# A change to a kernel

A Trainium2 kernel in raw Bass. Each change is traced through the code before it is run; then its result is given, and at the end why.

## The inputs

From the reference program:

~~~python
kernel_name = 'mk_xattn_ffn_d1_seqx_r4_7cec41'
~~~

The reference program's inputs, by name, type and shape:

~~~text
x: float32 [32, 256, 256]
ctx_1024: float32 [32, 77, 256]
mask_BxS2_bk0: bool [32, 77]
L0_xattn_ln_x_g: float32 [256]
L0_xattn_ln_x_b: float32 [256]
L0_xattn_ln_l_g: float32 [256]
L0_xattn_ln_l_b: float32 [256]
L0_xattn_q_gamma: float32 [64]
L0_xattn_k_gamma: float32 [64]
L0_xattn_W_q: float32 [256, 256]
L0_xattn_W_kv: float32 [256, 512]
L0_xattn_W_out: float32 [256, 256]
L0_xattn_b_out: float32 [256]
L0_ffn_gate_weight: float32 [8, 256]
L0_ffn_gate_bias: float32 [8]
L0_ffn_up_weights: float32 [8, 128, 256]
L0_ffn_down_weights: float32 [8, 256, 128]
L0_ffn_shared_up_weight: float32 [512, 256]
L0_ffn_shared_down_weight: float32 [256, 512]
~~~

## The kernel

This version passes the check below. Parts that the changes do not touch are left out, as marked.

~~~python
from contextlib import ExitStack
import concourse.bass as bass
from concourse import mybir
F32 = mybir.dt.float32
F32R = mybir.dt.float32r
U8 = mybir.dt.uint8
ALU = mybir.AluOpType
ACT = mybir.ActivationFunctionType
AX_X = mybir.AxisListType.X
LN_EPS = 1e-5
RMS_EPS = 1e-8
MASKED = 3.0e38
ROUTED_SCALE = 2.5
DMA = 16
def build(nc, x, ctx_in, mask, g_x, b_x, g_l, b_l, q_gamma, k_gamma, w_q, w_kv, w_out, b_out,
          gate_t, gate_bias, up_t, down_t, out):
    B, S, D = x.shape
    C = ctx_in.shape[1]
    P = 128
    DH = q_gamma.shape[0]
    H = D // DH
    T = S // P
    FT = D // P
    KEYS = S + C
    CH = 3
    KC = KEYS // CH
    KPAD = KEYS + KEYS % 2
    E = gate_t.shape[1]
    F = up_t.shape[1] // P
    FS = F - E
    PAIRS = F // 2
    SP_PAIRS = FS // 2
    U = T * H
    G = E // 4
    assert KC * CH == KEYS and KC <= P and D == 256 and S == 256 and 2 * DH == P and FS == 4
    ACC = 1 + 2 * E
    with ExitStack() as stack:
        def sb(name, shape, dt=F32):
            return stack.enter_context(nc.sbuf_tensor(name, shape, dt))
        def sem(name):
            return stack.enter_context(nc.semaphore(name))
        ident = sb("ident", [P, P])
# ... lines 43 to 49 left out
        gam_qk = sb("gam_qk", [P, 1])
# ... lines 51 to 80 left out
        k_scale = sb("k_scale", [KC, CH * H])
        k_rms = sb("k_rms", [KC, CH, D])
        v_sb = sb("v_sb", [KC, CH, D])
        k_hi, k_lo = sb("k_hi", [P, FT, KPAD], F32R), sb("k_lo", [P, FT, KPAD], F32R)
# ... lines 85 to 90 left out
        PT_RING = 3
# ... lines 92 to 127 left out
        HID_RING = 3
# ... lines 129 to 132 left out
        attn_ps = stack.enter_context(nc.psum_tensor("attn_ps", [P, 4, 512], F32))
        up_ps = stack.enter_context(nc.psum_tensor("up_ps", [P, 2, 512], F32))
        down_ps = stack.enter_context(nc.psum_tensor("down_ps", [P, 2, 512], F32))
# ... lines 136 to 148 left out
        k_sq_done, v_done, k_hi_done = sem("k_sq_done"), sem("v_done"), sem("k_hi_done")
# ... lines 150 to 154 left out
        k_sum_done, k_norm_done, k_rms_done, k_lo_done = sem("k_sum_done"), sem("k_norm_done"), sem("k_rms_done"), sem("k_lo_done")
        masked_done, neg_max_done = sem("masked_done"), sem("neg_max_done")
        row_inv_done, attn_done, at_lo_done, x1_done = sem("row_inv_done"), sem("attn_done"), sem("at_lo_done"), sem("x1_done")
        ln2_step, var2_done, x2_hat_done, x2_lo_done = sem("ln2_step"), sem("var2_done"), sem("x2_hat_done"), sem("x2_lo_done")
        logits_done, router_step = sem("logits_done"), sem("router_step")
        hid_hi_done, acc_done = sem("hid_hi_done"), sem("acc_done")
        rstd1_done, ln_lo_done, x_res_done = sem("rstd1_done"), sem("ln_lo_done"), sem("x_res_done")
        q_scale_done, k_scale_done, rstd2_done, hid_lo_done = sem("q_scale_done"), sem("k_scale_done"), sem("rstd2_done"), sem("hid_lo_done")
        PARTS = (slice(1, 3), slice(0, 1))
        K_ORDER = (1, 0, 2)
        LN1_STEPS = 2 * (T + 1)
        LN2_STEPS = 2 * T
        ROUTER_STEPS = 23
        block = stack.enter_context(nc.Block())
        def steps(eng, step):
            step(0, False, True)
            step(1, True, True)
            with eng.Fori(2, B - 1) as b:
                step(b, True, True)
            step(B - 1, True, False)
        @block.sync
        def _(sp):
            def load(b, first):
                if not first:
                    sp.wait_ge(x_hat_done, b)
                    sp.wait_ge(x_res_done, b)
                    sp.wait_ge(mask_done, b)
                sp.dma_start(x_in[:], x[b].rearrange("(t p) d -> p t d", p=P)).then_inc(x_loaded, DMA)
                sp.dma_start(c_in[:], ctx_in[b]).then_inc(c_loaded, DMA)
                sp.dma_start(mask_in[:], mask[b].partition_broadcast(P)).then_inc(mask_loaded, DMA)
            def store(b):
                sp.wait_ge(acc_done, b * ACC + ACC)
                sp.dma_start(out[b].rearrange("(t p) d -> p t d", p=P), acc[:]).then_inc(stored, DMA)
# ... lines 188 to 195 left out
            def step(b, experts, following):
                if following and not (isinstance(b, int) and b == 0):
                    load(b + 1, False)
                if experts:
                    store(b - 1)
# ... lines 201 to 204 left out
        def _(pe):
            def split_product(out_ap, stationary, moving, first, last):
                (s_hi, s_lo), (m_hi, m_lo) = stationary, moving
                nc.tensor.matmul(out_ap, s_hi, m_hi, start=first, stop=False)
                nc.tensor.matmul(out_ap, s_hi, m_lo, start=False, stop=False)
                return nc.tensor.matmul(out_ap, s_lo, m_hi, start=False, stop=last)
            def transpose_ln(b, experts):
                pe.wait_ge(x_hat_done, b + 1)
                if not (isinstance(b, int) and b == 0) and not experts:
                    pe.wait_ge(q_lo_done, b)
                    pe.wait_ge(q_norm_done, b)
                for ft in range(FT):
                    if experts:
                        pe.wait_ge(relu_done, (b - 2) * PAIRS + PAIRS - 1 + ft)
                    for t in range(T):
                        nc.tensor.transpose(up_ps[:, ft, t * P:(t + 1) * P], x_hat[:, t, ft * P:(ft + 1) * P], ident[:])
                    nc.tensor.transpose(up_ps[:, ft, S:KEYS], c_hat[:, ft * P:(ft + 1) * P],
                                        ident[0:C, 0:C]).then_inc(lnt_ps, 1)
            def project_q(b):
                for ft in range(FT):
                    for k in range(FT):
                        cols = slice(ft * P, (ft + 1) * P)
                        last = split_product(up_ps[:, 0, ft * S:(ft + 1) * S],
                                             (w_hi[:, k, cols], w_lo[:, k, cols]),
                                             (ln_hi[:, k, 0:S], ln_lo[:, k, 0:S]), k == 0, k == FT - 1)
                last.then_inc(q_ps, 1)
            def project_kv(b, c):
                if c == 1:
                    pe.wait_ge(ln_hi_done, (b + 1) * FT)
                    pe.wait_ge(ln_lo_done, (b + 1) * FT)
                if not (isinstance(b, int) and b == 0):
                    pe.wait_ge(pt_done, b * U - {1: 2, 2: 1, 0: 0}[c])
                rows = slice(c * KC, (c + 1) * KC)
                for k in range(FT):
                    last = split_product(attn_ps[0:KC, c, :], (ln_hi[:, k, rows], ln_lo[:, k, rows]),
                                         (w_hi[:, k, D:3 * D], w_lo[:, k, D:3 * D]), k == 0, k == FT - 1)
                last.then_inc(kv_ps, 1)
            def sum_q_squares(b, first):
                pe.wait_ge(q_sq_done, b + 1)
                if first:
                    pe.wait_ge(head_sel_done, 1)
                for t in range(T):
                    for ft in range(FT):
                        last = nc.tensor.matmul(up_ps[:, 1, t * H + 2 * ft:t * H + 2 * ft + 2],
                                                q_sq[:, ft, t * P:(t + 1) * P], head_sel[:], start=True, stop=True)
                last.then_inc(qn_ps, 1)
            def transpose_k(b):
                pe.wait_ge(v_done, b + 1)
                for i, c in enumerate(K_ORDER):
                    pe.wait_ge(k_rms_done, b * CH + max(i + 1, 2))
                    for ft in range(FT):
                        last = nc.tensor.transpose(attn_ps[:, ft, c * KC:(c + 1) * KC],
                                                   k_rms[:, c, ft * P:(ft + 1) * P], ident[0:KC, 0:KC])
                        if i == CH - 1:
                            last.then_inc(kt_ps, 1)
            def scores(b, u):
                t, h = divmod(u, H)
                if u < 2:
                    pe.wait_ge(k_hi_done, b * FT + u + 1)
                    pe.wait_ge(k_lo_done, b * FT + u + 1)
                elif u >= 3:
                    pe.wait_ge(masked_done, b * U + u - 2)
                ft, rows = h // 2, slice((h % 2) * DH, (h % 2 + 1) * DH)
                cols = slice(t * P, (t + 1) * P)
                split_product(attn_ps[:, u % 3, 0:KPAD], (q_hi[rows, ft, cols], q_lo[rows, ft, cols]),
                              (k_hi[rows, ft, :], k_lo[rows, ft, :]), True, True).then_inc(score_ps, 1)
            def transpose_probs(b, u):
                pe.wait_ge(prob_done, b * U + u + 1)
                if u < 3:
                    pe.wait_ge(masked_done, b * U + 6 + u)
                else:
                    pe.wait_ge(pt_done, b * U + u - 2)
                for c in range(CH):
                    last = nc.tensor.transpose(attn_ps[0:KC, (u + 2) % 3, c * P:(c + 1) * P],
                                               probs[:, u, c * KC:(c + 1) * KC], ident[:])
                last.then_inc(pt_ps, 1)
            def probs_times_v(b, u, first):
                if u == 0:
                    if not first:
                        pe.wait_ge(x2_lo_done, b)
                        pe.wait_ge(logits_done, b)
                pe.wait_ge(pt_done, b * U + u + 1)
                h = u % H
                for c in range(CH):
                    last = nc.tensor.matmul(attn_ps[:, 3, u * DH:(u + 1) * DH],
                                            probs_t[:, u % PT_RING, c * P:(c + 1) * P],
                                            v_sb[:, c, h * DH:(h + 1) * DH], start=(c == 0), stop=(c == CH - 1))
                last.then_inc(pv_ps, 1)
            def transpose_attn(b, following):
                pe.wait_ge(attn_done, b + 1)
                if following:
                    pe.wait_ge(ln_full_done, (b + 2) * FT)
                else:
                    pe.wait_ge(relu_done, b * PAIRS)
                for t in range(T):
                    for ft in range(FT):
                        last = nc.tensor.transpose(up_ps[:, 1, ft * S + t * P:ft * S + (t + 1) * P],
                                                   attn[:, t * H + 2 * ft:t * H + 2 * ft + 2, :], ident[:])
                last.then_inc(at_ps, 1)
            def project_out(b):
                pe.wait_ge(at_hi_done, b + 1)
                pe.wait_ge(at_lo_done, b + 1)
                for t in range(T):
                    for k in range(FT):
                        cols = slice(t * P, (t + 1) * P)
                        last = split_product(attn_ps[:, 3, t * D:(t + 1) * D], (at_hi[:, k, cols], at_lo[:, k, cols]),
                                             (w_hi[:, k, 3 * D:4 * D], w_lo[:, k, 3 * D:4 * D]), k == 0, k == FT - 1)
                last.then_inc(out_ps, 1)
            def transpose_x2(b):
                pe.wait_ge(x2_hat_done, b + 1)
                for t in range(T):
                    for ft in range(FT):
                        last = nc.tensor.transpose(attn_ps[:, 3, ft * S + t * P:ft * S + (t + 1) * P],
                                                   x2_hat[:, t, ft * P:(ft + 1) * P], ident[:])
                last.then_inc(x2t_ps, 1)
            def router(b):
                pe.wait_ge(x2_hi_done, b + 1)
                pe.wait_ge(x2_lo_done, b + 1)
                for t in range(T):
                    for k in range(FT):
                        rows = slice(t * P, (t + 1) * P)
                        nc.tensor.matmul(attn_ps[:, 3, 2 * t * E:2 * (t + 1) * E], x2_hi[:, k, rows],
                                         gate_parts[:, k, :], start=k == 0, stop=False)
                        last = nc.tensor.matmul(attn_ps[:, 3, 2 * t * E:(2 * t + 1) * E], x2_lo[:, k, rows],
                                                gate_parts[:, k, 0:E], start=False, stop=k == FT - 1)
                last.then_inc(logit_ps, 1)
            def up(b, p, first, following=True):
                if first and p == 0:
                    pe.wait_ge(w_lo_done, 3)
# ... lines 334 to 348 left out
            def hidden(f, t):
                cols = slice((f % 2) * S + t * P, (f % 2) * S + (t + 1) * P)
                slot = (f // 2) % HID_RING
                return hid_hi[:, slot, cols], hid_lo[:, slot, cols]
            def down_shared(b, t, first):
                if t == 0:
                    pe.wait_ge(hid_hi_done, b * PAIRS + SP_PAIRS)
                    pe.wait_ge(hid_lo_done, b * PAIRS + SP_PAIRS)
                    if not first:
                        pe.wait_ge(acc_done, b * ACC)
                for f in range(FS):
                    last = split_product(down_ps[:, 0, t * D:(t + 1) * D], hidden(f, t),
                                         (down_hi[:, f, :], down_lo[:, f, :]), f == 0, f == FS - 1)
                if t == T - 1:
                    last.then_inc(down_done, 1)
            def down_expert(b, e, first):
                f = FS + e
                pe.wait_ge(hid_hi_done, b * PAIRS + f // 2 + 1)
                pe.wait_ge(hid_lo_done, b * PAIRS + f // 2 + 1)
                if e > 0:
                    pe.wait_ge(acc_done, b * ACC + 2 * e - 1)
                elif not first:
                    pe.wait_ge(acc_done, b * ACC - 2)
                for t in range(T):
                    last = split_product(down_ps[:, (e + 1) % 2, t * D:(t + 1) * D], hidden(f, t),
                                         (down_hi[:, f, :], down_lo[:, f, :]), True, True)
                last.then_inc(down_done, 1)
            def step(b, experts, following):
                first = isinstance(b, int) and b == 0
                f, f_first = (b - 1, isinstance(b, int) and b == 1)
                def ffn(what, n):
                    if experts:
                        if what == "up":
                            up(f, n, f_first)
                        elif what == "shared":
                            down_shared(f, n, f_first)
                        else:
                            down_expert(f, n, f_first)
# ... lines 387 to 418 left out
                ffn("up", 5)
                probs_times_v(b, 4, first)
                ffn("down", 3)
                if following:
                    transpose_ln(b + 1, experts)
                probs_times_v(b, 5, first)
                transpose_probs(b, 6)
                ffn("down", 4)
                transpose_probs(b, 7)
                probs_times_v(b, 6, first)
                probs_times_v(b, 7, first)
                if following:
                    project_kv(b + 1, 1)
                transpose_attn(b, following)
                if following:
                    project_kv(b + 1, 2)
                ffn("down", 5)
                project_out(b)
                if following:
                    project_kv(b + 1, 0)
                    project_q(b + 1)
                ffn("down", 6)
                ffn("down", 7)
                transpose_x2(b)
            pe.wait_ge(consts, 1)
            transpose_ln(0, False)
# ... lines 445 to 466 left out
        def _(act):
            def split_hi(n, dst, src):
                nc.scalar.activation(dst, src, ACT.Copy).then_inc(w_hi_done, 1)
            def ln_full(b, first):
                if not first:
                    act.wait_ge(ln_hi_done, b * FT)
                    act.wait_ge(ln_lo_done, b * FT)
                for ft in range(FT):
                    act.wait_ge(lnt_ps, b * FT + ft + 1)
                    for k, cols in enumerate((slice(0, S), slice(S, KEYS))):
                        last = nc.scalar.activation(ln_t[:, ft, cols], up_ps[:, ft, cols], ACT.Identity,
                                                    bias=ln_b[:, k, ft:ft + 1], scale=ln_g[:, k, ft:ft + 1])
                    last.then_inc(ln_full_done, 1)
            def q_out(b, first):
                act.wait_ge(q_ps, b + 1)
                if not first:
                    act.wait_ge(score_ps, b * U)
                    act.wait_ge(qn_ps, b)
                qv = up_ps[:, 0, :].rearrange("p (f s) -> p f s", f=FT)
                nc.scalar.activation(q_hi[:], qv, ACT.Copy).then_inc(q_hi_done, 1)
                nc.scalar.activation(q_sq[:], qv, ACT.Square).then_inc(q_sq_done, 1)
            def k_squares(b, part, first):
                act.wait_ge(kv_ps, b * CH + 2 + part)
                if not first:
                    act.wait_ge(k_sum_done, b * 2)
                nc.scalar.activation(k_sq[:, PARTS[part], :], attn_ps[0:KC, PARTS[part], 0:D],
                                     ACT.Square).then_inc(k_sq_done, 1)
            def v_out(b, first):
                if not first:
                    act.wait_ge(pv_ps, b * U)
                nc.scalar.activation(v_sb[:], attn_ps[0:KC, 0:CH, D:2 * D], ACT.Copy).then_inc(v_done, 1)
            def k_high(b, first):
                for ft in range(FT):
                    act.wait_ge(kt_ps, b * FT + ft + 1)
                    if not first:
                        act.wait_ge(score_ps, b * U)
                    nc.scalar.activation(k_hi[:, ft, 0:KEYS], attn_ps[:, ft, 0:KEYS], ACT.Copy,
                                         scale=gam_qk[:]).then_inc(k_hi_done, 1)
            def softmax(b, u, first):
                act.wait_ge(neg_max_done, b * T + u // H + 1)
                if not first:
                    act.wait_ge(pt_ps, b * U - U + u + 1)
                    act.wait_ge(row_inv_done, b)
                nc.scalar.activation(probs[:, u, :], masked[:, u, :], ACT.Exp, bias=neg_max[:, u:u + 1],
                                     scale=q_scale[:, u:u + 1], accum_out=row_sum[:, u:u + 1]).then_inc(prob_done, 1)
            def pt_out(b, u, first):
                act.wait_ge(pt_ps, b * U + u + 1)
                if not first or u >= PT_RING:
                    act.wait_ge(pv_ps, b * U + u + 1 - PT_RING)
                nc.scalar.activation(probs_t[:, u % PT_RING, :], attn_ps[0:KC, (u + 2) % 3, 0:CH * P],
                                     ACT.Copy).then_inc(pt_done, 1)
            def attn_high(b, first):
                act.wait_ge(at_ps, b + 1)
                if not first:
                    act.wait_ge(out_ps, b)
                nc.scalar.activation(at_hi[:], up_ps[:, 1, :].rearrange("p (f s) -> p f s", f=FT),
                                     ACT.Copy).then_inc(at_hi_done, 1)
            def x2_high(b, first):
                act.wait_ge(x2t_ps, b + 1)
                if not first:
                    act.wait_ge(up_done, b * PAIRS)
                nc.scalar.activation(x2_hi[:], attn_ps[:, 3, :].rearrange("p (f s) -> p f s", f=FT),
                                     ACT.Copy).then_inc(x2_hi_done, 1)
            def router_exp(b, first):
                act.wait_ge(logits_done, b + 1)
                if not first:
                    act.wait_ge(router_step, (b - 1) * ROUTER_STEPS + 1)
                nc.scalar.activation(exp_neg[:], logits[:], ACT.Exp, scale=-1.0).then_inc(exp_neg_done, 1)
            def hidden(b, p, first):
                act.wait_ge(up_done, b * PAIRS + p + 1)
                nc.scalar.activation(relu_sb[:, p % 2, :], up_ps[:, p % 2, :], ACT.Relu).then_inc(relu_done, 1)
                act.wait_ge(relu_done, b * PAIRS + p + 1)
                if not first or p >= 2:
                    act.wait_ge(hid_hi_done, b * PAIRS + p - 1)
                    act.wait_ge(hid_lo_done, b * PAIRS + p - 1)
                nc.scalar.activation(relu2[:, p % 2, :], relu_sb[:, p % 2, :], ACT.Square).then_inc(relu2_done, 1)
            def step(b, experts, following):
# ... lines 544 to 558 left out
                for u in range(4):
                    softmax(b, u, first)
                pt_out(b, 0, first)
                ffn(3)
                pt_out(b, 1, first)
                softmax(b, 4, first)
                pt_out(b, 2, first)
                softmax(b, 5, first)
                ffn(4)
                softmax(b, 6, first)
                softmax(b, 7, first)
                pt_out(b, 3, first)
                pt_out(b, 4, first)
                pt_out(b, 5, first)
                ffn(5)
                if following:
                    ln_full(b + 1, False)
                pt_out(b, 6, first)
                pt_out(b, 7, first)
                attn_high(b, first)
                if following:
                    k_squares(b + 1, 0, False)
                    k_squares(b + 1, 1, False)
                    v_out(b + 1, False)
                    q_out(b + 1, False)
                x2_high(b, first)
            act.wait_ge(weights_in, 4 * DMA)
            nc.scalar.activation(gate_parts[:, :, 0:E], gate_stage[:], ACT.Copy)
            split_hi(0, w_hi[:], w_stage[:])
            act.wait_ge(vectors_in, 10 * DMA)
            ln_full(0, True)
            k_squares(0, 0, True)
            k_squares(0, 1, True)
            v_out(0, True)
            q_out(0, True)
            steps(act, step)
            hidden(B - 1, 0, False)
            router_exp(B - 1, False)
            for p in range(1, PAIRS):
                hidden(B - 1, p, False)
        @block.vector
        def _(dve):
            def carry():
                nc.vector.memset(carrier[:], 0.0)
            def layer_norm1(b, first):
# ... lines 604 to 612 left out
                dve.wait_ge(ln1_step, k + T + 1)
                nc.vector.tensor_scalar(mask_row[:, S:KEYS], mask_in[:], -1.0, MASKED, ALU.add, ALU.mult).then_inc(mask_done, 1)
                if first:
                    dve.wait_ge(zeroed, 1)
# ... lines 617 to 622 left out
                nc.vector.tensor_scalar(var1[:, 0:T], mv1[:, 0:T, 1], 1.0 + LN_EPS, LN_EPS * LN_EPS, ALU.mult, ALU.add)
                nc.vector.tensor_scalar(var1[0:C, T:T + 1], mv1[0:C, T, 1:2], LN_EPS, None, ALU.add).then_inc(var1_done, 1)
            def normalize1(b, first):
                dve.wait_ge(rstd1_done, b + 1)
                if not first:
                    dve.wait_ge(lnt_ps, b * FT)
                for t in range(T):
                    nc.vector.tensor_scalar(x_hat[:, t, :], x_in[:, t, :], mv1[:, t, 0:1], rstd1[:, t:t + 1],
                                            ALU.subtract, ALU.mult)
                nc.vector.tensor_scalar(c_hat[:], c_in[:], mv1[0:C, T, 0:1], rstd1[0:C, T:T + 1],
                                        ALU.subtract, ALU.mult).then_inc(x_hat_done, 1)
            def ln_high(b, first):
                if not first:
                    dve.wait_ge(q_ps, b)
                for ft in range(FT):
                    dve.wait_ge(ln_full_done, b * FT + ft + 1)
                    nc.vector.tensor_copy(ln_hi[:, ft, :], ln_t[:, ft, :]).then_inc(ln_hi_done, 1)
            def q_low(b):
                dve.wait_ge(q_hi_done, b + 1)
                dve.wait_ge(q_sq_done, b + 1)
                nc.vector.tensor_tensor(q_lo[:], up_ps[:, 0, :].rearrange("p (f s) -> p f s", f=FT), q_hi[:],
                                        ALU.subtract).then_inc(q_lo_done, 1)
            def q_norms(b, first):
                dve.wait_ge(qn_ps, b + 1)
                if not first:
                    dve.wait_ge(q_scale_done, b)
                nc.vector.tensor_scalar(q_norm[:], up_ps[:, 1, 0:U], DH * RMS_EPS * RMS_EPS, None,
                                        ALU.max).then_inc(q_norm_done, 1)
            def k_norms(b, part, first):
                cs = PARTS[part]
                cols = slice(cs.start * H, cs.stop * H)
                dve.wait_ge(k_sq_done, b * 2 + part + 1)
                nc.vector.tensor_reduce(k_sum[:, cols], k_sq[:, cs, :].rearrange("p c (h d) -> p (c h) d", d=DH), AX_X,
                                        ALU.add).then_inc(k_sum_done, 1)
                dve.wait_ge(k_sum_done, b * 2 + part + 1)
                if not first:
                    dve.wait_ge(k_scale_done, b * 2)
                nc.vector.tensor_scalar(k_norm[:, cols], k_sum[:, cols], 1.0 / DH, RMS_EPS * RMS_EPS, ALU.mult,
                                        ALU.max).then_inc(k_norm_done, 1)
            def k_normalize(b, c, first):
                dve.wait_ge(k_scale_done, b * 2 + (2 if c == 0 else 1))
                dve.wait_ge(v_done, b + 1)
                if not first:
                    dve.wait_ge(kt_ps, b * FT)
                nc.vector.tensor_tensor(
                    k_rms[:, c, :].rearrange("p (h d) -> p h d", d=DH),
                    attn_ps[0:KC, c, 0:D].rearrange("p (h d) -> p h d", d=DH),
                    k_scale[:, c * H:(c + 1) * H].unsqueeze(2).to_broadcast([KC, H, DH]),
                    ALU.mult).then_inc(k_rms_done, 1)
            def k_low(b, ft):
                dve.wait_ge(k_hi_done, b * FT + ft + 1)
                nc.vector.scalar_tensor_tensor(k_lo[:, ft, 0:KEYS], attn_ps[:, ft, 0:KEYS], gam_qk[:],
                                               k_hi[:, ft, 0:KEYS], ALU.mult, ALU.subtract).then_inc(k_lo_done, 1)
            def mask_scores(b, u, first):
                if u % 2 == 0:
                    dve.wait_ge(score_ps, b * U + u + 2)
                    if not first:
                        dve.wait_ge(prob_done, b * U - U + u + 2)
                    if u == 0:
                        dve.wait_ge(mask_done, b + 1)
                    carry()
                nc.vector.tensor_tensor_reduce(masked[:, u, :], attn_ps[:, u % 3, 0:KEYS], mask_row[:], 1.0, -MASKED,
                                               ALU.add, ALU.max, row_max[:, u:u + 1]).then_inc(masked_done, 1)
            def negate_max(b, t):
                cols = slice(t * H, (t + 1) * H)
                dve.wait_ge(masked_done, b * U + (t + 1) * H)
                dve.wait_ge(q_scale_done, b + 1)
                nc.vector.scalar_tensor_tensor(neg_max[:, cols], row_max[:, cols], -1.0, q_scale[:, cols],
                                               ALU.mult, ALU.mult).then_inc(neg_max_done, 1)
            def invert_sums(b):
                dve.wait_ge(prob_done, b * U + U)
                nc.vector.reciprocal(row_inv[:], row_sum[:]).then_inc(row_inv_done, 1)
            def attn_out(b, first):
                dve.wait_ge(row_inv_done, b + 1)
                dve.wait_ge(pv_ps, b * U + U)
                if not first:
                    dve.wait_ge(at_ps, b)
                nc.vector.tensor_tensor(attn[:], attn_ps[:, 3, :].rearrange("p (u d) -> p u d", d=DH),
                                        row_inv[:].unsqueeze(2).to_broadcast([P, U, DH]), ALU.mult).then_inc(attn_done, 1)
            def attn_low(b):
                dve.wait_ge(at_hi_done, b + 1)
                nc.vector.tensor_tensor(at_lo[:], up_ps[:, 1, :].rearrange("p (f s) -> p f s", f=FT), at_hi[:],
                                        ALU.subtract).then_inc(at_lo_done, 1)
            def layer_norm2(b, first):
                k = b * LN2_STEPS
                dve.wait_ge(out_ps, b + 1)
                dve.wait_ge(x_res_done, b + 1)
                nc.vector.tensor_tensor(x1[:], attn_ps[:, 3, :].rearrange("p (t d) -> p t d", d=D), x_res[:],
                                        ALU.add).then_inc(x1_done, 1)
                dve.wait_ge(x1_done, b + 1)
                for t in range(T):
                    nc.vector.bn_stats(stats2[:, t, :], x1[:, t, :]).then_inc(ln2_step, 1)
                dve.wait_ge(ln2_step, k + T)
                carry()
                for t in range(T):
                    nc.vector.bn_aggr(mv2[:, t, :], stats2[:, t, :]).then_inc(ln2_step, 1)
                dve.wait_ge(ln2_step, k + LN2_STEPS)
                if not first:
                    dve.wait_ge(rstd2_done, b)
                nc.vector.tensor_scalar(var2[:], mv2[:, :, 1], LN_EPS, None, ALU.add).then_inc(var2_done, 1)
            def normalize2(b, first):
                dve.wait_ge(rstd2_done, b + 1)
                if not first:
                    dve.wait_ge(x2t_ps, b)
                for t in range(T):
                    last = nc.vector.tensor_scalar(x2_hat[:, t, :], x1[:, t, :], mv2[:, t, 0:1], rstd2[:, t:t + 1],
                                                   ALU.subtract, ALU.mult)
                last.then_inc(x2_hat_done, 1)
            def x2_low(b):
                dve.wait_ge(x2_hi_done, b + 1)
                nc.vector.tensor_tensor(x2_lo[:], attn_ps[:, 3, :].rearrange("p (f s) -> p f s", f=FT), x2_hi[:],
                                        ALU.subtract).then_inc(x2_lo_done, 1)
            def route(b, *levels):
                for level in levels:
                    route_level(b, level)
            def route_level(b, level):
# ... lines 739 to 795 left out
                elif level == 16:
                    nc.vector.tensor_scalar(pick_eps[:], pick_sum[:], 1e-20, None, ALU.add).then_inc(router_step, 1)
                elif level == 17:
                    nc.vector.reciprocal(pick_inv[:], pick_eps[:]).then_inc(router_step, 1)
                elif level == 18:
                    nc.vector.scalar_tensor_tensor(route_w[:], picked[:], ROUTED_SCALE,
                                                   pick_inv[:].unsqueeze(2).to_broadcast([P, T, E]),
                                                   ALU.mult, ALU.mult).then_inc(router_step, 1)
            def hidden_high(b, p, first):
                dve.wait_ge(relu2_done, b * PAIRS + p + 1)
                used = {0: -4, 1: -2, 2: 0, 3: 1, 4: 1, 5: 3}[p]
                if p >= HID_RING or not first:
                    dve.wait_ge(down_done, b * (E + 1) + used)
                nc.vector.tensor_copy(hid_hi[:, p % HID_RING, :], relu2[:, p % 2, :]).then_inc(hid_hi_done, 1)
            def add_shared(b, first):
                dve.wait_ge(down_done, b * (E + 1) + 1)
                if not first:
                    dve.wait_ge(stored, b * DMA)
                nc.vector.tensor_tensor(acc[:], down_ps[:, 0, :].rearrange("p (t d) -> p t d", d=D), x1[:],
                                        ALU.add).then_inc(acc_done, 1)
            def add_expert(b, e):
                dve.wait_ge(down_done, b * (E + 1) + e + 2)
                if e == 0:
                    dve.wait_ge(router_step, b * ROUTER_STEPS + ROUTER_STEPS)
                for t in range(T):
                    dve.wait_ge(acc_done, b * ACC + (2 * e + t if e else 1))
                    nc.vector.scalar_tensor_tensor(acc[:, t, :], down_ps[:, (e + 1) % 2, t * D:(t + 1) * D],
                                                   route_w[:, t, e:e + 1], acc[:, t, :], ALU.mult,
                                                   ALU.add).then_inc(acc_done, 1)
            def split_lo(dst, src, hi):
                nc.vector.tensor_tensor(dst, src, hi, ALU.subtract).then_inc(w_lo_done, 1)
            def step(b, experts, following):
                first = isinstance(b, int) and b == 0
                f, f_first = b - 1, isinstance(b, int) and b == 1
                def high(p):
                    if experts:
                        hidden_high(f, p, f_first)
                def add(e):
                    if experts:
                        add_expert(f, e)
                def routing(*levels):
                    if experts:
                        route(f, *levels)
                k_low(b, 0)
                k_low(b, 1)
                high(0)
                high(1)
                routing(0, 1, 2, 3)
                if first:
                    dve.wait_ge(w_hi_done, 2)
                    split_lo(up_lo[:], up_stage[:], up_hi[:])
                    dve.wait_ge(w_hi_done, 3)
                    split_lo(down_lo[:], down_stage[:], down_hi[:])
                mask_scores(b, 0, first)
                mask_scores(b, 1, first)
                routing(4, 5, 6)
                mask_scores(b, 2, first)
                mask_scores(b, 3, first)
                routing(7)
                negate_max(b, 0)
                routing(8)
                high(2)
                routing(9, 10)
                mask_scores(b, 4, first)
                mask_scores(b, 5, first)
# ... lines 861 to 878 left out
                high(4)
                add(2)
                high(5)
                add(3)
                if following:
                    ln_high(b + 1, False)
                invert_sums(b)
                add(4)
                attn_out(b, first)
                attn_low(b)
                if following:
                    k_norms(b + 1, 0, False)
                add(5)
                layer_norm2(b, first)
                if following:
                    k_norms(b + 1, 1, False)
                normalize2(b, first)
                if following:
                    for c in K_ORDER:
                        k_normalize(b + 1, c, False)
                    q_low(b + 1)
                x2_low(b)
                add(6)
                if following:
                    q_norms(b + 1, False)
                add(7)
            for h in range(2):
                for block_head in range(2):
                    last = nc.vector.memset(head_sel[h * DH:(h + 1) * DH, block_head:block_head + 1], float(h == block_head))
            last.then_inc(head_sel_done, 1)
            layer_norm1(0, True)
            dve.wait_ge(vectors_in, 10 * DMA)
            nc.vector.tensor_tensor(gam_qk[:], gam_q[:], gam_k[:], ALU.mult).then_inc(gamma_done, 1)
            normalize1(0, True)
            dve.wait_ge(w_hi_done, 1)
            nc.vector.tensor_tensor(gate_parts[:, :, E:2 * E], gate_stage[:], gate_parts[:, :, 0:E], ALU.subtract)
            split_lo(w_lo[:], w_stage[:], w_hi[:])
            ln_high(0, True)
            k_norms(0, 0, True)
            k_norms(0, 1, True)
            for c in K_ORDER:
                k_normalize(0, c, True)
            q_low(0)
            q_norms(0, True)
            dve.wait_ge(gamma_done, 1)
            steps(dve, step)
            f = B - 1
            hidden_high(f, 0, False)
            route(f, *range(10))
            hidden_high(f, 1, False)
            route(f, *range(10, 19))
# ... lines 930 to 941 left out
        def _(pool):
            def inverse_root(dst, src, done):
                nc.gpsimd.tensor_tensor(dst, src, minus_half[0:src.shape[0], 0:src.shape[1]], ALU.pow).then_inc(done, 1)
            def rstd_first(b, first):
                pool.wait_ge(var1_done, b + 1)
                if not first:
                    pool.wait_ge(x_hat_done, b)
                inverse_root(rstd1[:], var1[:], rstd1_done)
            def ln_low(b):
                for ft in range(FT):
                    pool.wait_ge(ln_hi_done, b * FT + ft + 1)
                    nc.gpsimd.tensor_tensor(ln_lo[:, ft, :], ln_t[:, ft, :], ln_hi[:, ft, :],
                                            ALU.subtract).then_inc(ln_lo_done, 1)
            def residual(b, first):
                pool.wait_ge(x_loaded, b * DMA + DMA)
                if not first:
                    pool.wait_ge(x1_done, b)
                nc.gpsimd.tensor_tensor(x_res[:], x_in[:], bout_row[:].unsqueeze(1).to_broadcast([P, T, D]),
                                        ALU.add).then_inc(x_res_done, 1)
            def q_scales(b, first):
                pool.wait_ge(q_norm_done, b + 1)
                if not first:
                    pool.wait_ge(prob_done, b * U)
                inverse_root(q_scale[:], q_norm[:], q_scale_done)
            def k_scales(b, part, first):
                cols = slice(PARTS[part].start * H, PARTS[part].stop * H)
                pool.wait_ge(k_norm_done, b * 2 + part + 1)
                if not first:
                    pool.wait_ge(k_rms_done, b * CH)
                inverse_root(k_scale[:, cols], k_norm[:, cols], k_scale_done)
            def rstd_second(b, first):
                pool.wait_ge(var2_done, b + 1)
                if not first:
                    pool.wait_ge(x2_hat_done, b)
                inverse_root(rstd2[:], var2[:], rstd2_done)
            def hidden_low(b, p):
                pool.wait_ge(hid_hi_done, b * PAIRS + p + 1)
                nc.gpsimd.tensor_tensor(hid_lo[:, p % HID_RING, :], relu2[:, p % 2, :], hid_hi[:, p % HID_RING, :],
                                        ALU.subtract).then_inc(hid_lo_done, 1)
            def step(b, experts, following):
                first = isinstance(b, int) and b == 0
                def low(p):
                    if experts:
                        hidden_low(b - 1, p)
# ... lines 986 to 999 left out
            for dst, src in ((ln_g[:, 0, :], g_l), (ln_g[:, 1, :], g_x), (ln_b[:, 0, :], b_l), (ln_b[:, 1, :], b_x)):
                pool.dma_start(dst, src).then_inc(vectors_in, DMA)
            for h in range(2):
                rows = slice(h * DH, (h + 1) * DH)
                pool.dma_start(gam_q[rows, :], q_gamma.rearrange("(d a) -> d a", a=1)).then_inc(vectors_in, DMA)
                pool.dma_start(gam_k[rows, :], k_gamma.rearrange("(d a) -> d a", a=1)).then_inc(vectors_in, DMA)
            pool.dma_start(bout_row[:], b_out.partition_broadcast(P)).then_inc(vectors_in, DMA)
            pool.dma_start(gbias[:], gate_bias.partition_broadcast(P)).then_inc(vectors_in, DMA)
            nc.gpsimd.memset(minus_half[:], -0.5)
            nc.gpsimd.memset(mask_row[:, 0:S], 0.0)
# ... lines 1010 to 1013 left out
            nc.gpsimd.memset(lower[:], 0.0).then_inc(zeroed, 1)
            pool.wait_ge(zeroed, 2)
            for e in range(1, E):
                nc.gpsimd.memset(lower[:, e, 0:e], 1.0)
# ... lines 1018 to 1028 left out
_INS = ["x", "ctx", "mask", "g_x", "b_x", "g_l", "b_l", "q_gamma", "k_gamma", "w_q", "w_kv", "w_out", "b_out",
        "gate_t", "gate_bias", "up_t", "down_t"]
def kernel(x, ctx_1024, mask_BxS2_bk0, L0_xattn_ln_x_g, L0_xattn_ln_x_b, L0_xattn_ln_l_g, L0_xattn_ln_l_b,
# ... lines 1032 to 1038 left out
    up, down = np.asarray(L0_ffn_up_weights), np.asarray(L0_ffn_down_weights)
# ... lines 1040 to 1049 left out
    for name, a in zip(_INS, given):
        a = np.ascontiguousarray(a)
        arrays[f"in_{name}"] = a
        args.append(nc.dram_tensor(f"in_{name}", a.shape, mybir.dt.from_np(a.dtype), kind="ExternalInput").ap())
    out = nc.dram_tensor("out", x.shape, mybir.dt.float32, kind="ExternalOutput").ap()
# ... lines 1055 to 1058 left out
~~~

## The check

Each version is built for the chip and then run in the instruction-level simulator with its race detector on. The run must end, and the outputs must be finite and agree with the reference within bounds. A version can fail by a data race, a semaphore race, a deadlock, NaN or inf, wrong values, a read of memory that it has not written, or a refusal by the build. The simulator fills memory that was never written with NaN and refuses most reads of bytes that still belong to an earlier tile.

## Change 1, to the kernel above

~~~diff
--- before.py
+++ after.py
@@ -161,7 +161,6 @@
         rstd1_done, ln_lo_done, x_res_done = sem("rstd1_done"), sem("ln_lo_done"), sem("x_res_done")
         q_scale_done, k_scale_done, rstd2_done, hid_lo_done = sem("q_scale_done"), sem("k_scale_done"), sem("rstd2_done"), sem("hid_lo_done")
         PARTS = (slice(1, 3), slice(0, 1))
-        K_ORDER = (1, 0, 2)
         LN1_STEPS = 2 * (T + 1)
         LN2_STEPS = 2 * T
         ROUTER_STEPS = 23
@@ -249,13 +248,15 @@
                                                 q_sq[:, ft, t * P:(t + 1) * P], head_sel[:], start=True, stop=True)
                 last.then_inc(qn_ps, 1)
             def transpose_k(b):
-                pe.wait_ge(v_done, b + 1)
-                for i, c in enumerate(K_ORDER):
-                    pe.wait_ge(k_rms_done, b * CH + max(i + 1, 2))
+                for part in range(2):
+                    pe.wait_ge(k_rms_done, b * 2 + part + 1)
+                    if part == 0:
+                        pe.wait_ge(v_done, b * 2 + 1)
                     for ft in range(FT):
-                        last = nc.tensor.transpose(attn_ps[:, ft, c * KC:(c + 1) * KC],
-                                                   k_rms[:, c, ft * P:(ft + 1) * P], ident[0:KC, 0:KC])
-                        if i == CH - 1:
+                        for c in range(PARTS[part].start, PARTS[part].stop):
+                            last = nc.tensor.transpose(attn_ps[:, 1 + ft, c * KC:(c + 1) * KC],
+                                                       k_rms[:, c, ft * P:(ft + 1) * P], ident[0:KC, 0:KC])
+                        if part == 1:
                             last.then_inc(kt_ps, 1)
             def scores(b, u):
                 t, h = divmod(u, H)
@@ -283,6 +284,7 @@
                     if not first:
                         pe.wait_ge(x2_lo_done, b)
                         pe.wait_ge(logits_done, b)
+                    pe.wait_ge(v_done, b * 2 + 2)
                 pe.wait_ge(pt_done, b * U + u + 1)
                 h = u % H
                 for c in range(CH):
@@ -425,6 +427,7 @@
                 transpose_probs(b, 6)
                 ffn("down", 4)
                 transpose_probs(b, 7)
+                ffn("down", 5)
                 probs_times_v(b, 6, first)
                 probs_times_v(b, 7, first)
                 if following:
@@ -432,7 +435,6 @@
                 transpose_attn(b, following)
                 if following:
                     project_kv(b + 1, 2)
-                ffn("down", 5)
                 project_out(b)
                 if following:
                     project_kv(b + 1, 0)
@@ -491,16 +493,17 @@
                     act.wait_ge(k_sum_done, b * 2)
                 nc.scalar.activation(k_sq[:, PARTS[part], :], attn_ps[0:KC, PARTS[part], 0:D],
                                      ACT.Square).then_inc(k_sq_done, 1)
-            def v_out(b, first):
+            def v_out(b, part, first):
                 if not first:
                     act.wait_ge(pv_ps, b * U)
-                nc.scalar.activation(v_sb[:], attn_ps[0:KC, 0:CH, D:2 * D], ACT.Copy).then_inc(v_done, 1)
+                nc.scalar.activation(v_sb[:, PARTS[part], :], attn_ps[0:KC, PARTS[part], D:2 * D],
+                                     ACT.Copy).then_inc(v_done, 1)
             def k_high(b, first):
                 for ft in range(FT):
                     act.wait_ge(kt_ps, b * FT + ft + 1)
                     if not first:
                         act.wait_ge(score_ps, b * U)
-                    nc.scalar.activation(k_hi[:, ft, 0:KEYS], attn_ps[:, ft, 0:KEYS], ACT.Copy,
+                    nc.scalar.activation(k_hi[:, ft, 0:KEYS], attn_ps[:, 1 + ft, 0:KEYS], ACT.Copy,
                                          scale=gam_qk[:]).then_inc(k_hi_done, 1)
             def softmax(b, u, first):
                 act.wait_ge(neg_max_done, b * T + u // H + 1)
@@ -565,10 +568,10 @@
                 pt_out(b, 2, first)
                 softmax(b, 5, first)
                 ffn(4)
+                pt_out(b, 3, first)
                 softmax(b, 6, first)
+                pt_out(b, 4, first)
                 softmax(b, 7, first)
-                pt_out(b, 3, first)
-                pt_out(b, 4, first)
                 pt_out(b, 5, first)
                 ffn(5)
                 if following:
@@ -577,9 +580,9 @@
                 pt_out(b, 7, first)
                 attn_high(b, first)
                 if following:
-                    k_squares(b + 1, 0, False)
-                    k_squares(b + 1, 1, False)
-                    v_out(b + 1, False)
+                    for part in range(2):
+                        k_squares(b + 1, part, False)
+                        v_out(b + 1, part, False)
                     q_out(b + 1, False)
                 x2_high(b, first)
             act.wait_ge(weights_in, 4 * DMA)
@@ -587,9 +590,9 @@
             split_hi(0, w_hi[:], w_stage[:])
             act.wait_ge(vectors_in, 10 * DMA)
             ln_full(0, True)
-            k_squares(0, 0, True)
-            k_squares(0, 1, True)
-            v_out(0, True)
+            for part in range(2):
+                k_squares(0, part, True)
+                v_out(0, part, True)
             q_out(0, True)
             steps(act, step)
             hidden(B - 1, 0, False)
@@ -659,19 +662,21 @@
                     dve.wait_ge(k_scale_done, b * 2)
                 nc.vector.tensor_scalar(k_norm[:, cols], k_sum[:, cols], 1.0 / DH, RMS_EPS * RMS_EPS, ALU.mult,
                                         ALU.max).then_inc(k_norm_done, 1)
-            def k_normalize(b, c, first):
-                dve.wait_ge(k_scale_done, b * 2 + (2 if c == 0 else 1))
-                dve.wait_ge(v_done, b + 1)
+            def k_normalize(b, part, first):
+                cs = PARTS[part]
+                n = cs.stop - cs.start
+                dve.wait_ge(k_scale_done, b * 2 + part + 1)
+                dve.wait_ge(v_done, b * 2 + part + 1)
                 if not first:
                     dve.wait_ge(kt_ps, b * FT)
                 nc.vector.tensor_tensor(
-                    k_rms[:, c, :].rearrange("p (h d) -> p h d", d=DH),
-                    attn_ps[0:KC, c, 0:D].rearrange("p (h d) -> p h d", d=DH),
-                    k_scale[:, c * H:(c + 1) * H].unsqueeze(2).to_broadcast([KC, H, DH]),
-                    ALU.mult).then_inc(k_rms_done, 1)
+                    k_rms[:, cs, :].rearrange("p c (h d) -> p c h d", d=DH),
+                    attn_ps[0:KC, cs, 0:D].rearrange("p c (h d) -> p c h d", d=DH),
+                    k_scale[:, cs.start * H:cs.stop * H].rearrange("p (c h) -> p c h", c=n).unsqueeze(3)
+                    .to_broadcast([KC, n, H, DH]), ALU.mult).then_inc(k_rms_done, 1)
             def k_low(b, ft):
                 dve.wait_ge(k_hi_done, b * FT + ft + 1)
-                nc.vector.scalar_tensor_tensor(k_lo[:, ft, 0:KEYS], attn_ps[:, ft, 0:KEYS], gam_qk[:],
+                nc.vector.scalar_tensor_tensor(k_lo[:, ft, 0:KEYS], attn_ps[:, 1 + ft, 0:KEYS], gam_qk[:],
                                                k_hi[:, ft, 0:KEYS], ALU.mult, ALU.subtract).then_inc(k_lo_done, 1)
             def mask_scores(b, u, first):
                 if u % 2 == 0:
@@ -840,7 +845,7 @@
                 k_low(b, 1)
                 high(0)
                 high(1)
-                routing(0, 1, 2, 3)
+                routing(0)
                 if first:
                     dve.wait_ge(w_hi_done, 2)
                     split_lo(up_lo[:], up_stage[:], up_hi[:])
@@ -848,7 +853,7 @@
                     split_lo(down_lo[:], down_stage[:], down_hi[:])
                 mask_scores(b, 0, first)
                 mask_scores(b, 1, first)
-                routing(4, 5, 6)
+                routing(1, 2, 3, 4, 5, 6)
                 mask_scores(b, 2, first)
                 mask_scores(b, 3, first)
                 routing(7)
@@ -885,17 +890,17 @@
                 invert_sums(b)
                 add(4)
                 attn_out(b, first)
+                add(5)
                 attn_low(b)
                 if following:
                     k_norms(b + 1, 0, False)
-                add(5)
                 layer_norm2(b, first)
                 if following:
                     k_norms(b + 1, 1, False)
+                    k_normalize(b + 1, 0, False)
                 normalize2(b, first)
                 if following:
-                    for c in K_ORDER:
-                        k_normalize(b + 1, c, False)
+                    k_normalize(b + 1, 1, False)
                     q_low(b + 1)
                 x2_low(b)
                 add(6)
@@ -916,8 +921,8 @@
             ln_high(0, True)
             k_norms(0, 0, True)
             k_norms(0, 1, True)
-            for c in K_ORDER:
-                k_normalize(0, c, True)
+            k_normalize(0, 0, True)
+            k_normalize(0, 1, True)
             q_low(0)
             q_norms(0, True)
             dve.wait_ge(gamma_done, 1)
@@ -967,7 +972,7 @@
                 cols = slice(PARTS[part].start * H, PARTS[part].stop * H)
                 pool.wait_ge(k_norm_done, b * 2 + part + 1)
                 if not first:
-                    pool.wait_ge(k_rms_done, b * CH)
+                    pool.wait_ge(k_rms_done, b * 2)
                 inverse_root(k_scale[:, cols], k_norm[:, cols], k_scale_done)
             def rstd_second(b, first):
                 pool.wait_ge(var2_done, b + 1)
~~~

### Trace

1. The diff, hunk by hunk.
 - K_ORDER is removed.
 - transpose_k: two parts, target banks `1 + ft`, `k_rms_done` counted two per batch, `v_done` awaited at b*2+1.
 - probs_times_v: new `v_done` wait at b*2+2.
 - PE step: down 5 moves ahead of probs_times_v 6.
 - v_out: split by part.
 - k_high: reads bank `1 + ft`.
 - ACT step: pt_out 3 and 4 interleave with softmax 6 and 7; k_squares and v_out alternate, in the prologue too.
 - k_normalize: per part, 4-D operands. k_low: bank `1 + ft`.
 - DVE step: routing 1..3 after masks 0 and 1; add(5) before attn_low; k_normalize(b+1,0) before normalize2; the prologue follows.
 - k_scales: waits `b * 2`.

2. Counts. k_normalize increments `k_rms_done` once per part, so batch 0 gives 1, 2, batch 1 gives 3, 4, and the last gives 2B-1, 2B. transpose_k waits b*2+part+1: 1, 2; then 3, 4. k_scales for batch b waits b*2, all of batch b-1. `v_done` has the same two per batch, and its printed waits are b*2+1 (transpose_k), b*2+part+1 (k_normalize) and b*2+2 (probs_times_v). Each has one incrementing engine, ACT or DVE, which the PSUM page calls strict FIFO. No printed wait keeps the old scale.

3. Banks 1 and 2 at transpose_k part 0. They hold K and V of c=1,2. Are their readers finished? k_squares part 0 precedes v_out part 0 on ACT, whose increment is awaited as b*2+1; k_normalize part 0 is awaited through `k_rms_done`. Bank 0 may still be read by v_out part 1 or k_normalize part 1, but PE writes only banks 1 and 2 here, so no bank is shared.

4. Part 1 needs `k_rms_done` b*2+2. It adds columns 0:KC to banks 1 and 2; with KEYS at most 384 everything lies inside 512 columns. kt_ps is incremented after ft=0 and after ft=1 of part 1, and matmuls complete in program order per the TensorE page, so part 0 columns are in place too. k_high(0) then reads bank 1 while PE finishes bank 2. k_low(0) reads bank 1 after k_hi_done +1 while ACT reads bank 2. Transposes overwrite, so untouched columns keep their data.

5. scores(b,0) writes bank 0. Previously its k_hi/k_lo waits covered that bank's reader; now those read bank 1. Who covers bank 0's V reader? k_normalize part 1 executes `dve.wait_ge(v_done, b * 2 + part + 1)`, that is b*2+2, before its increment, and PE awaited that increment in transpose_k. So v_out part 1 and k_normalize part 1 are both finished. scores(b,1) writes bank 1 after k_hi and k_lo reached b*FT+2; bank 1's readers are the ft=0 pair. scores(b,2) has no wait of its own and writes bank 2, whose readers are the ft=1 pair already awaited by scores 1. Bank 2 is therefore free as long as scores follow u order; the PE step lines that place them are left out.

6. v_sb. The first read is probs_times_v(b,0), guarded by v_done b*2+2. Its overwrite waits pv_ps b*U for both parts. k_rms is overwritten after kt_ps b*FT, the last transposes of the preceding batch.

7. Operands of k_normalize. Part 0 has output [KC,2,4,64], PSUM input with steps 512, 64, 1, and scale steps 4, 1, 0. That is three free dimensions besides the partition one, and all start at partition 0. It has one PSUM tensor input, as the PSUM page requires. Reading two banks at once is allowed by the advanced details page of the Trainium skill. Part 1 has n=1, cols 0:4. The columns of k_scale match what k_scales part writes: 4:12 and 0:4.

8. Bank sharing between ACT and DVE in the new order. DVE k_normalize(b+1,0) reads banks 1 and 2 after v_done b'*2+1; ACT is then at most in k_squares 1 or v_out 1, on bank 0. k_normalize 1 waits for the second v_done. PE project_kv(b+1,0) writes bank 0 while ACT reads banks 1 and 2, and k_squares 1 waits kv_ps b'*CH+3. layer_norm2 reads bank 3. All are disjoint.

9. Can k_normalize(b+1,0) before normalize2 hang? It needs k_scale_done b'*2+1 from Pool, fed by k_norms part 0, already issued. Pool's rstd_second needs var2_done, also earlier on DVE. Whichever of these comes first on Pool (its step lines are left out), neither printed Pool wait needs x2_hat of batch b. ACT's v_out 0 needs pv_ps and kv_ps, which PE provides before needing x2_hat. No cycle appears.

10. down 5: f=9, waits hid +5, the same pair as down 4 just before it, and acc_done 9. add(3) ends at 2*3+3=9 and stands before invert_sums on DVE. add(3) follows high(5), which needs ACT hidden 5. That follows pt_out(5), which needs transposes up to 5 and pv_ps 3, all ahead on PE. Bank: (5+1)%2=0, last read by add(3). down 6 waits 11 (add 4), down 7 waits 13 (add 5). add(5) then needs down_done 7 of its batch, issued before probs_times_v 6 and 7, while attn_out already required those. Its acc waits are 10 and 11, the two increments of add(4).

11. pt_out(3) ahead of softmax 6. transpose_probs(3) needs prob_done 4 and pt_done 1; 4 needs 5 and 2; 5 needs 6 and 3. transpose_probs(6), the first to need prob 7, follows probs_times_v 5. Softmax 6 unblocks only invert_sums besides. `prob_done` and `pt_done` still rise in u order, so bank reuse and project_kv's counts (b'*U-2, -1, 0) hold.

12. Routing. Level 0 now has masks 0 and 1 behind it, and levels 1..6 run together. route_level is left out in part; the tail already calls `range(10)` with 3 and 4 adjacent, so the adjacency has a visible precedent in the same function with the same data flow. Masks 0 and 1 need score_ps 2, and printed PE score code waits for nothing from routing. ACT's first softmax needs negate_max, which already stood behind routing(7), so router_exp's position is no new condition. Masks touch masked and row_max, not routing buffers.

13. The first batch: prologue order k_squares 0, v_out 0, k_squares 1, v_out 1 gives k_sq_done 1, 2 and v_done 1, 2. DVE k_norms 0, 1 then k_normalize 0, 1 need exactly these. K_ORDER has no remaining printed use.

14. Weighing. The riskiest new access is scores(b,0) writing bank 0, no longer behind its own k_hi/k_lo reader; it is closed by k_normalize's `v_done` wait together with transpose_k's `k_rms_done` wait. The remaining doubt lies in omitted step lines. The forecast is a pass.

Verdict before the run: it passes the check (chance of passing: 88 in 100).

### Result

The version passed the check.

## Why change 1 passed

A near version deadlocked:

~~~text
DeadlockException: Deadlock detected!
simulate(): machine quiescent with 16 timeline(s) still parked — deadlock:
  Core 0: PL waits for DVE, DVE waits for PL.
  The program has branches, so an instruction said to be still to come may never run.
  Core 0: PL is stuck at I-3370 (TensorTensor, kernel.py:949): k_rms_done (Sem150) is 2 and must be >= 3. DVE I-2443 (TensorTensor, kernel.py:672) would add 1, but comes 1 instruction after I-2442, where DVE is stuck; 5 more instructions would add to it.
[cut]
~~~

From that version to this one:

~~~diff
--- before.py
+++ after.py
@@ -973,5 +973,5 @@
                 pool.wait_ge(k_norm_done, b * 2 + part + 1)
                 if not first:
-                    pool.wait_ge(k_rms_done, b * CH)
+                    pool.wait_ge(k_rms_done, b * 2)
                 inverse_root(k_scale[:, cols], k_norm[:, cols], k_scale_done)
             def rstd_second(b, first):
~~~

The change makes `k_normalize` increment `k_rms_done` once per part, two per batch instead of CH = 3. It could break most easily at a consumer left on the old scale. `k_scales` now waits `pool.wait_ge(k_rms_done, b * 2)`, so batch 1 asks for 2, which batch 0 has already delivered.

The near version kept `b * CH`. Its message shows Pool stuck with `k_rms_done` at 2, needing 3. The third increment comes from DVE I-2443, one instruction after I-2442, where DVE is stuck. The printed part of the message does not name that wait's semaphore; it is likely the `k_scale_done` wait in `k_normalize(1, 0)`, which only `k_scales` can satisfy. Pool and DVE thus wait for each other. Before the change, three calls per batch supplied 3, so `b * CH` was right there.

The deciding rule comes from the code and is confirmed by the message: a cumulative wait must ask for no more than the increments available before the waiter goes on. `transpose_k` was rescaled likewise to `b * 2 + part + 1`. Bank 0's new exposure before `scores(b, 0)` is closed by `k_normalize`'s wait for `v_done` at `b * 2 + part + 1` and `transpose_k`'s wait for its increment. A chip run is not run.

The trace in hindsight. The forecast was right. Step 2 decided it: it recounted `k_rms_done`, including the `k_scales` wait. Step 5 closed bank 0.

Step 8 is false in "ACT is then at most in k_squares 1 or v_out 1": ACT may also be in `q_out`, reading `up_ps` bank 0, which is still disjoint.

Step 11 is false in "Softmax 6 unblocks only invert_sums besides": `invert_sums` needs 8 increments, so also softmax 7, as do `transpose_probs(b, 7)`, the next batch's `mask_scores` at u = 6 and `q_scales`.

Steps 5, 9, 10 and 12 lean partly on left-out order or routing lines. The pass settles those doubts for the simulator's check only.

To carry over. When a change merges instructions that increment a cumulative semaphore, recount every wait on it across all engines, including buffer-reuse waits whose factor first matters in batch 1.
